# A change to a kernel

A Trainium2 kernel in Tile. Each change is traced through the code before it is run; then its result is given, and at the end why.

## The inputs

The reference program's inputs, by name, type and shape:

~~~text
x: float32 [32, 128, 128]
cond_1024: float32 [32, 128]
L0_cond_weight: float32 [128, 128]
L0_attn_W_qkv: float32 [128, 3072]
L0_attn_W_out: float32 [1024, 128]
L0_cond2_W_f: float32 [128, 128]
L0_cond2_b_f: float32 [128]
L0_cond2_W_i: float32 [128, 128]
L0_cond2_b_i: float32 [128]
L0_cond2_W_h: float32 [128, 128]
L0_cond2_b_h: float32 [128]
L0_ffn_cn_w1: float32 [128, 128]
L0_ffn_cn_b1: float32 [128]
L0_ffn_cn_w2: float32 [128, 64]
L0_ffn_cn_b2: float32 [64]
L0_ffn_cn_w3: float32 [64, 32]
L0_ffn_cn_b3: float32 [32]
L0_ffn_cn_w4: float32 [32, 1]
L0_ffn_cn_b4: float32 [1]
L0_ffn_gc_w1: float32 [128, 64]
L0_ffn_gc_b1: float32 [64]
L0_ffn_gc_w2: float32 [64, 32]
L0_ffn_gc_b2: float32 [32]
L0_ffn_gc_w3: float32 [32, 1]
L0_ffn_gc_b3: float32 [1]
L0_ffn_adaptive_range: float32 [1]
L1_cond_gate_w: float32 [384, 4]
L1_cond_gate_b: float32 [4]
L1_cond_time_w: float32 [128, 8]
L1_cond_time_b: float32 [8]
L1_cond_ew1: float32 [4, 128, 512]
L1_cond_eb1: float32 [4, 512]
L1_cond_ew2: float32 [4, 512, 128]
L1_cond_eb2: float32 [4, 128]
L1_cond_sw1: float32 [128, 512]
L1_cond_sb1: float32 [512]
L1_cond_sw2: float32 [512, 128]
L1_cond_sb2: float32 [128]
L1_attn_Wq: float32 [128, 128]
L1_attn_bq: float32 [128]
L1_attn_Wk: float32 [128, 128]
L1_attn_bk: float32 [128]
L1_attn_Wv: float32 [128, 128]
L1_attn_bv: float32 [128]
L1_attn_gamma: float32 [128]
L1_attn_beta: float32 [128]
L1_cond2_base_layer: float32 [128, 128]
L1_cond2_w1: float32 [128, 128]
L1_cond2_b1: float32 [128]
L1_cond2_w2: float32 [128, 2048]
L1_cond2_b2: float32 [2048]
L1_cond2_ln_g: float32 [128]
L1_cond2_ln_b: float32 [128]
L1_ffn_slot_init: float32 [64, 128]
L1_ffn_w1: float32 [256, 64]
L1_ffn_b1: float32 [64]
L1_ffn_w2: float32 [64, 64]
L1_ffn_b2: float32 [64]
L1_ffn_tau: float32 [1]
L1_ffn_Wih: float32 [384, 128]
L1_ffn_Whh: float32 [384, 128]
L1_ffn_bih: float32 [384]
L1_ffn_bhh: float32 [384]
L1_ffn_wq: float32 [128, 32]
L1_ffn_bq: float32 [32]
L1_ffn_wk: float32 [128, 32]
L1_ffn_bk: float32 [32]
L1_ffn_wv: float32 [128, 128]
L1_ffn_bv: float32 [128]
L1_ffn_ln_g: float32 [128]
L1_ffn_ln_b: float32 [128]
L1_ffn_wvp: float32 [128, 128]
L1_ffn_bvp: float32 [128]
L1_ffn_wo: float32 [128, 128]
L1_ffn_bo: float32 [128]
~~~

## The kernel

This version passes the check below. Parts that the changes do not touch are left out, as marked.

~~~python
import math
from contextlib import ExitStack
import numpy as np
import concourse.bacc as bacc
import concourse.bass as bass
import concourse.tile as tile
from concourse import mybir
from concourse.bass_utils import run_bass_kernel_spmd
F32 = mybir.dt.float32
BF16 = mybir.dt.bfloat16
U32 = mybir.dt.uint32
I32 = mybir.dt.int32
AF = mybir.ActivationFunctionType
ALU = mybir.AluOpType
AX = mybir.AxisListType
P = 128
B = 32
S = 128
D = 128
NT = B * S
CB = 4
CH = CB * S
NCH = NT // CH
NEG = -1e30
IMM = -3.0e38
LH = S // 3
def _rows(a):
    a = np.asarray(a)
    out = np.zeros((P, a.shape[1]), np.float32)
    out[: a.shape[0]] = a
    return out
def _col(v):
    v = np.asarray(v)
    return v.reshape(v.shape[0], 1)
def _rep(v, n=P):
    v = np.asarray(v).reshape(1, -1)
    return np.broadcast_to(v, (n, v.shape[1]))
def _const_causal():
    q, k = np.arange(P)[:, None], np.arange(P)[None, :]
    return np.where(k <= q, 0.0, NEG).astype(np.float32)
def _const_twist():
    t = np.zeros((P, P), np.float32)
    for j in range(P):
        t[(j + 64) % P, j] = 1.0 if j < 32 or j >= 96 else -1.0
    return t
def _const_headmask():
    p, j = np.arange(P)[:, None] % 32 // 8, np.arange(4)[None, :]
    return np.where(p == j, 1.0 / math.sqrt(8.0), 0.0).astype(np.float32)
def _const_rankmask():
    p, j = np.arange(P)[:, None] // 8, np.arange(16)[None, :]
    return (p == j).astype(np.float32)
def _const_reset():
    r = np.ones((P, CH), np.float32)
    r[:, ::S] = 0.0
    return r
def _const_before():
    e, j = np.arange(4)[:, None], np.arange(4)[None, :]
    return np.broadcast_to((j < e).astype(np.float32).reshape(1, 16), (2 * CB, 16))
EW = 512 + 512 + 4 + 1 + S
# ... lines 60 to 72 left out
def _packs(i):
    g = lambda n: np.asarray(i[n])
    f = lambda n: g("L1_ffn_" + n)
    cond = g("cond_1024")
    c = lambda n: g("L1_cond_" + n)
    n0 = lambda n: g("L0_ffn_" + n)
    base = [
        ("ident", np.eye(P, dtype=np.float32)),
# ... lines 81 to 92 left out
        ("cn_b2", _col(np.tile(n0("cn_b2"), 2))),
        ("cn_b3", _col(np.tile(n0("cn_b3"), 2))),
# ... lines 95 to 109 left out
        ("f_b1", _col(np.tile(f("b1"), 2))),
# ... lines 111 to 123 left out
    mix = [
# ... lines 125 to 130 left out
        ("cn_w3", np.tile(n0("cn_w3"), (2, 1))),
        ("cn_w4", np.tile(np.broadcast_to(n0("cn_w4"), (32, P)), (2, 1))),
# ... lines 133 to 137 left out
    moe = [
# ... lines 139 to 142 left out
        ("before", _const_before()),
        ("experts", _rep(np.arange(4, dtype=np.float32), 2 * CB)),
        ("row0", 4.0 * np.arange(P, dtype=np.float32)[:, None]),
        ("sw1", c("sw1")),
# ... lines 147 to 159 left out
    ffn = [
        ("f_w1a", f("w1")[:D]),
        ("f_w1b", np.tile(f("w1")[D:], (1, 2))),
        ("f_w2", np.tile(f("w2"), (2, 1))),
# ... lines 164 to 177 left out
class Staggered:
    def __init__(self, *lags):
        self.lags, self.items, self.t = lags, [], 0
    def push(self, *stages):
        self.items.append(stages)
        self._step()
    def _step(self):
        for k, lag in enumerate(self.lags):
            n = self.t - lag
            if 0 <= n < len(self.items) and k < len(self.items[n]) and self.items[n][k]:
                self.items[n][k]()
        self.t += 1
    def flush(self):
        for _ in range(max(self.lags)):
            self._step()
def program(ctx, tc, out, xT, packs, where):
    nc = tc.nc
    pinned = []
    class Pinned:
        def __init__(self, engine):
            self.engine = engine
        def __getattr__(self, name):
            f = getattr(self.engine, name)
            def call(*args, **kwargs):
                ins = f(*args, **kwargs)
                return tc.keep_in_program_order(ins) if pinned else ins
            return call
    V, G, A, T = Pinned(nc.vector), nc.gpsimd, nc.scalar, Pinned(nc.tensor)
    wpool = ctx.enter_context(tc.tile_pool(name="weights", bufs=1))
    psum = ctx.enter_context(tc.tile_pool(name="psum", bufs=1, space=bass.MemoryType.PSUM))
    small = ctx.enter_context(tc.tile_pool(name="small", bufs=1))
    loaded = {}
    def load(name, pool, eng):
        ap = packs[name]
        t = pool.tile([P, ap.shape[1]], F32, tag="w_" + name, name="w_" + name)
        n = ap.shape[1]
        step = 2048
        for c0 in range(0, n, step):
            c1 = min(n, c0 + step)
            eng.dma_start(t[:, c0:c1], ap[:, c0:c1])
        loaded[name] = t
    def w(name):
        pack, rows, c0, n = where[name]
        return loaded[pack][:rows, c0 : c0 + n]
    RING = "AABBBCCC"
    turn = {"all": 0, "scores": 0}
    short = []
    def bank(tag):
        return psum.tile([P, 512], F32, tag="ps" + tag, name="ps", bufs=RING.count(tag))
    def ps():
        if short:
            return bank("C")
        turn["all"] += 1
        return bank(RING[(turn["all"] - 1) % 8])
    def ps_scores():
        turn["scores"] += 1
        return bank(RING[(turn["scores"] - 1) % 5])
    def mm(out_, lhsT, rhs, start=True, stop=True):
        T.matmul(out_, lhsT=lhsT, rhs=rhs, start=start, stop=stop)
    def inner(ap, n):
        return ap.unsqueeze(2).to_broadcast([ap.shape[0], ap.shape[1], n])
    def outer(ap, n):
        return ap.unsqueeze(1).to_broadcast([ap.shape[0], n, ap.shape[1]])
    def tt(eng, out_, a, b, op):
        eng.tensor_tensor(out_, a, b, op)
    X = wpool.tile([P, NT], F32, tag="X", name="X")
    load("base", wpool, nc.sync)
    for g in range(NCH):
        (nc.sync if g % 2 else nc.scalar).dma_start(X[:, bass.ts(g, CH)], xT[:, bass.ts(g, CH)])
    def col(g):
        return X[:, bass.ts(g, CH)]
    def b3(ap):
        return ap.rearrange("p (b s) -> p b s", s=S)
# ... lines 251 to 254 left out
    def stile(shape, name):
        return small.tile(shape, F32, tag=name, name=name)
    def rstd_of(var, shape, name, eps):
        t = stile(shape, name)
        V.tensor_scalar(t, var, eps, None, ALU.add)
        A.activation(t, t, AF.Sqrt)
        V.reciprocal(t, t)
        return t
# ... lines 263 to 282 left out
    def act(*args, **kwargs):
        return tc.keep_in_program_order(A.activation(*args, **kwargs))
    silu_c = stile([P, B], "silu_c")
    mpool = ctx.enter_context(tc.tile_pool(name="mixs", bufs=2))
    with (
        tc.tile_pool(name="a0w", bufs=1) as aw,
        tc.tile_pool(name="a0", bufs=2) as pool,
    ):
# ... lines 291 to 297 left out
        ident16 = wpool.tile([P, P], BF16, tag="ident16", name="ident16")
        V.tensor_copy(ident16, ident)
        causal16 = aw.tile([P, P], BF16, tag="causal16", name="causal16")
        V.tensor_copy(causal16, causal)
        zeros = wpool.tile([P, S], F32, tag="zeros", name="zeros")
        G.memset(zeros, 0.0)
        def const(name, src, scale):
            t = stile([P, 1], name)
            V.tensor_scalar(t, src, scale, None, ALU.mult)
            return t
# ... lines 308 to 312 left out
        def modulated(g):
            bs = slice(g * CB, (g + 1) * CB)
            xs = pool.tile([P, CH], F32, tag="xs", name="xs", bufs=1)
            tt(G, b3(xs), b3(col(g)), inner(ysT[:, bs], S), ALU.mult)
            p = ps()
            mm(p, w("cond_w"), xs)
            hTs[g] = pool.tile([P, CH], F32, tag="hT", name="hT")
            tt(V, b3(hTs[g]), b3(p), inner(dT[:, bs], S), ALU.mult)
        def projections(h):
            g, u = h // 2, h % 2
            qks[h], vs[h] = {}, {}
            def qk(i):
                c0 = (4 * u + i // 2) * P + (i % 2) * 1024
                p = ps()
                mm(p, w_qkv[:, c0 : c0 + P], hTs[g])
                t = pool.tile([P, CH], F32, tag="qk", name="qk", bufs=16)
                act(t, p, AF.Copy, scale=1.0 if i % 2 else 0.125)
                qks[h][i] = t
            def vv(b):
                c0 = 2048 + u * 512
                p = ps()
                mm(p, hTs[g][:, bass.ts(b, S)], w_qkv[:, c0 : c0 + 512])
                t = pool.tile([P, 8, 64], F32, tag="v", name="v", bufs=8)
                act(t, p.rearrange("p (h d) -> p h d", d=64), AF.Copy)
                vs[h][b] = t
            return [lambda i=i: qk(i) for i in range(8)] + [lambda b=b: vv(b) for b in range(4)]
        def unit(h, b):
            g = h // 2
            cs = bass.ts(b, S)
            at = {}
            if b == 0:
                oTs[h] = pool.tile([P, 4, CH], F32, tag="oT", name="oT")
            def scores():
# ... lines 346 to 352 left out
                s = pool.tile([P, 8, S], F32, tag="s_sb", name="s_sb", bufs=5)
                nm = pool.tile([P, 8], F32, tag="s_max", name="s_max", bufs=5)
# ... lines 355 to 359 left out
                sm = pool.tile([P, 8], F32, tag="s_sum", name="s_sum", bufs=5)
                half = pool.tile([P, 8, 64], F32, tag="s_half", name="s_half")
# ... lines 362 to 367 left out
            def turned():
                pT = pool.tile([P, 8, S], F32, tag="pT", name="pT", bufs=3)
                for par in range(2):
                    p = ps()
                    for i in range(4):
                        T.transpose(p[:, bass.ts(i, S)], at["s"][:, 4 * par + i, :], ident)
                    if par:
                        V.tensor_copy(pT[:, 4:8], b3(p))
                    else:
                        act(pT[:, 0:4], b3(p), AF.Copy)
                at["pT"] = pT
            def values():
                p = ps()
                for i in range(4):
                    for par in range(2):
                        mm(p[64 * par : 64 * par + 64, bass.ts(i, S)], vs[h][b][:, 2 * i + par, :], at["pT"][:, 4 * par + i, :])
                V.tensor_copy(oTs[h][:, :, cs], b3(p))
            def projected():
                u = h % 2
                p = ps()
                for m in range(4):
                    mm(p, w_out[:, bass.ts(4 * u + m, D)], oTs[h][:, m, :], start=(m == 0), stop=(m == 3))
                tt(V, col(g), col(g), p, ALU.add)
            return [scores, turned, values] + ([projected] if b == CB - 1 else [])
        Fs = {}
        def recurrence(g, three):
            bs = slice(g * CB, (g + 1) * CB)
            F = mpool.tile([P, CH], F32, tag="F", name="F", bufs=3)
            I, C, R = three
# ... lines 397 to 408 left out
            for k in range(2):
                V.reciprocal(R[:, bass.ts(k, CH // 2)], R[:, bass.ts(k, CH // 2)])
            yield
            tt(V, F, F, R, ALU.mult)
# ... lines 413 to 427 left out
        def twisted(g0, cyc, turned):
# ... lines 429 to 432 left out
            def first():
                at["h1"] = []
                for g in gs:
                    p = ps()
                    mm(p, w("cn_w1"), Fs[g])
                    h1 = mpool.tile([P, CH], F32, tag="h1", name="h1")
                    act(h1, p, AF.Gelu, bias=w("cn_b1"))
                    at["h1"].append(h1)
                if cyc == 0:
                    gct = mpool.tile([P, nb], F32, tag="gct", name="gct")
# ... lines 443 to 447 left out
                    at["g1"] = mpool.tile([64, nb], F32, tag="g1", name="g1")
                    act(at["g1"], p[:64, :nb], AF.Gelu, bias=w("gc_b1"))
            def second():
                p = ps()
                for k in range(2):
                    mm(p[64 * k : 64 * k + 64], w("cn_w2"), at["h1"][k])
                at["h2"] = mpool.tile([P, CH], F32, tag="h2", name="h2", bufs=1)
                act(at["h2"], p, AF.Gelu, bias=w("cn_b2"))
                if cyc == 0:
                    p = ps()
                    mm(p[:32, :nb], w("gc_w2"), at["g1"])
                    at["g2"] = mpool.tile([32, nb], F32, tag="g2", name="g2")
                    act(at["g2"], p[:32, :nb], AF.Gelu, bias=w("gc_b2"))
            def third():
# ... lines 462 to 465 left out
                at["h3"] = mpool.tile([64, CH], F32, tag="h3", name="h3", bufs=1)
                act(at["h3"], p[:64], AF.Gelu, bias=w("cn_b3"))
                if cyc == 0:
                    p = ps()
                    mm(p[:, :nb], w("gc_w3"), at["g2"])
                    tg = mpool.tile([P, nb], F32, tag="tg", name="tg")
                    act(tg, p[:, :nb], AF.Tanh, bias=hb3, scale=0.5)
                    cBs[g0] = mpool.tile([P, nb], F32, tag="cB", name="cB")
                    V.tensor_scalar(cBs[g0], tg, ar7, 0.1, ALU.mult, ALU.add)
            def fourth():
# ... lines 476 to 479 left out
                for k, g in enumerate(gs):
                    th = mpool.tile([P, CH], F32, tag="th", name="th")
# ... lines 482 to 484 left out
                    F, TF = Fs[g], turned[k]
                    if cyc == 0:
                        p = ps()
                        mm(p, w("twist"), F)
                        TF = p
                    if cyc < 2:
                        v = mpool.tile([P, CH], F32, tag="h1", name="v")
                        tt(G, v, th, F, ALU.mult)
                    tt(V, th, th, TF, ALU.mult)
                    tt(G if k else V, F, F, th, ALU.add)
                    if cyc < 2:
                        tt(V if cyc == 0 else G, turned[k], TF, v, ALU.subtract)
                    if cyc == 2:
                        tt(G, col(g), col(g), Fs[g], ALU.add)
# ... lines 499 to 501 left out
        def routed(g0):
            nb = 2 * CB
            bs = slice(g0 * CB, g0 * CB + nb)
            def rt(shape, name, dt=F32):
                return mpool.tile(shape, dt, tag="r_" + name, name="r_" + name, bufs=1)
            seg = rt([P, 3, nb], "seg")
            x3 = X[:, g0 * CH : (g0 + 2) * CH].rearrange("p (b s) -> p b s", s=S)
            for k, (s0, s1) in enumerate(((0, LH), (LH, 2 * LH), (2 * LH, S))):
                V.tensor_reduce(seg[:, k, :], x3[:, :, s0:s1], AX.X, ALU.add)
# ... lines 511 to 553 left out
            hotx = rt([nb, 2, 4], "hotx")
            tt(V, hotx, hot, outer(w("experts"), 2), ALU.mult)
            V.tensor_reduce(pick[:, 0:2], hotx, AX.X, ALU.add)
            tt(V, hotx, hot, outer(gl, 2), ALU.mult)
# ... lines 558 to 564 left out
            rows = small.tile([P, 2, nb], U32, tag=f"rows{g0}", name="rows")
# ... lines 566 to 579 left out
                    V,
                    xab[:, k].rearrange("p b r -> p r b"),
                    p[:, bass.ts(k, 256)].rearrange("p (r b) -> p r b", b=B),
                    inner(w("a_b2")[:, 8 * k : 8 * k + 8], B),
                    ALU.add,
                )
            p = ps()
            for k in range(2):
                T.transpose(
                    p[:, bass.ts(k, P)], xab[:, 1, 16 * k : 16 * k + 16, :].rearrange("p b r -> p (b r)"), ident
                )
            V.tensor_copy(xbT, p[:, :256].rearrange("p (k d) -> p k d", d=P))
            smean = stile([P, 1], "smean")
            V.tensor_reduce(smean, w("f_slotT"), AX.X, ALU.add)
            V.tensor_scalar(smean, smean, 1.0 / NS, None, ALU.mult)
            p = ps()
            mm(p[:, 0:1], w("f_w1b"), smean)
            tt(V, cb1, p[:, 0:1], w("f_b1"), ALU.add)
            V.tensor_scalar(itau, w("f_tau"), -1.0, None, ALU.mult)
            tt(V, itau, itau, w("f_tau"), ALU.max)
            V.tensor_scalar(itau, itau, 0.1, None, ALU.add)
            V.reciprocal(itau, itau)
            V.tensor_scalar(b2t, w("f_b2"), itau, None, ALU.mult)
            tt(V, bg, w("f_bih"), w("f_bhh"), ALU.add)
            V.tensor_scalar(bg, bg, 0.5, None, ALU.mult)
            p = ps()
            mm(p[:, :NS], w("f_whh")[:, 2 * P : 3 * P], w("f_slotT"))
            V.tensor_scalar(ghn, p[:, :NS], w("f_bhh")[:, 2:3], 0.5, ALU.add, ALU.mult)
            p = ps()
            mm(p[:, :P], w("f_wvpT"), w("f_wo"))
            V.tensor_copy(wvo, p[:, :P])
            bx = stile([P, P], "cw2")
            V.tensor_scalar(bx, ones, w("f_bvp"), None, ALU.mult)
            p = ps()
            mm(p[:, :P], bx, w("f_wo"))
            tt(V, bvo, p[:, :P], w("f_bo"), ALU.add)
        NS = 64
        xab = stile([P, 2, B, 8], "xab")
        xbT = stile([P, 2, P], "xbT")
        cb1 = stile([P, 1], "cb1")
        itau = stile([P, 1], "itau")
        b2t = stile([P, NS], "b2t")
        bg = stile([P, 3], "bg")
        ghn = stile([P, NS], "ghn")
        wvo = stile([P, P], "wvo")
        bvo = stile([P, P], "bvo")
        cBs = {}
        NH = 2 * NCH
        modulated(0)
        for piece in projections(0):
            piece()
        pipe = Staggered(0, 3, 4, 5)
        turned = {}
        running = []
        for h in range(NH + 1):
            pieces = projections(h + 1) if h + 1 < NH else []
            for b in range(CB):
                if h < NH:
                    pipe.push(*unit(h, b))
                else:
                    pipe.push()
                for gen in list(running):
                    if next(gen, gen) is gen:
                        running.remove(gen)
                if b == 1 and 3 <= h < NH and h % 2 == 1:
                    gen = recurrence((h - 3) // 2, [pool.tile([P, CH], F32, tag="rec%d" % i, name="rec", bufs=1) for i in range(3)])
                    next(gen)
                    running.append(gen)
                if b == 0 and h % 2 == 0 and h + 2 < NH:
                    modulated(h // 2 + 1)
                work = []
                k = h - 6
                if b == 2 and k >= 0 and k % 4 < 3:
                    if k % 4 == 0:
                        turned = [pool.tile([P, CH], F32, tag="tw%d" % i, name="tw", bufs=1) for i in range(2)]
                    work = twisted(2 * (k // 4), k % 4, turned)
                    if h == NH:
                        prepared()
                if b == 3 and 0 <= k < NH - 6 and k % 4 == 2:
                    running.append(routed(2 * (k // 4)))
                for i in range(4):
                    if work:
                        work[i]()
                    if i < 3 and pieces:
                        pieces[3 * b + i]()
        pipe.push()
    with tc.tile_pool(name="l1", bufs=1) as pool:
        hmask = w("hmask")
        V1 = []
        for i in range(2 * CB):
            v = pool.tile([P, 16, 32], F32, tag=f"v{i}", name="v1")
            G.memset(v[:, :, 8:32], 0.0)
            G.memset(v[:, :, 8:9], 1.0)
            V1.append(v)
        XMs, Rs, MVs, prep = {}, {}, {}, {}
        short.append(True)
        def experts(g):
            xm = XMs[g] = pool.tile([P, CH], F32, tag="xm", name="xm", bufs=3)
            rows, wB = picks[g - g % 2]
            at = {}
            def shared(k):
                p = bank("B")
                mm(p, w("sw1")[:, bass.ts(k, P)], col(g))
                hid = pool.tile([P, CH], F32, tag="he", name="hid", bufs=5)
                act(hid, p, AF.Gelu_apprx_tanh, bias=w("sb1")[:, k : k + 1])
                if k == 0:
                    at["p"] = bank("A")
                mm(at["p"], w("sw2")[:, bass.ts(k, D)], hid, start=(k == 0), stop=(k == 3))
                if k == 3:
                    act(xm, at["p"], AF.Identity, bias=w("sb2"))
            def chosen(i):
                b, r = i // 2, i % 2
                k = g % 2 * CB + b
                cs = bass.ts(b, S)
                if i % 4 == 0:
                    at["y"] = bank("A")
                y = at["y"][:, bass.ts(i % 4, S)]
                ew = pool.tile([P, EW], F32, tag="ew", name="ew", bufs=5)
                G.indirect_dma_start(ew, None, table, bass.IndirectOffsetOnAxis(ap=rows[:, r, k : k + 1], axis=0))
                p = bank("B")
                for j in range(4):
                    mm(p[:, bass.ts(j, S)], ew[:, bass.ts(j, P)], col(g)[:, cs])
                he = pool.tile([P, 4, S], F32, tag="he", name="he", bufs=5)
                for j in range(4):
                    act(he[:, j, :], p[:, bass.ts(j, S)], AF.Gelu_apprx_tanh, bias=ew[:, 1024 + j : 1025 + j])
                for j in range(4):
                    mm(y, ew[:, 512 + j * P : 512 + (j + 1) * P], he[:, j, :], start=(j == 0), stop=(j == 3))
                t = pool.tile([P, S], F32, tag="ye", name="ye", bufs=3)
                V.scalar_tensor_tensor(t, y, ew[:, 1028:1029], ew[:, 1029:EW], ALU.add, ALU.mult)
                V.scalar_tensor_tensor(xm[:, cs], t, wB[:, r, k : k + 1], xm[:, cs], ALU.mult, ALU.add)
            return [lambda k=k: shared(k) for k in range(4)] + [lambda i=i: chosen(i) for i in range(8)]
        def attention_inputs(g):
            xm = XMs[g]
            p = ps()
            mm(p, w("wq"), xm)
            qT = pool.tile([P, CH], F32, tag="qT", name="qT", bufs=2)
            act(qT, p, AF.Relu, bias=w("bq"))
            p = ps()
            mm(p, w("wk"), xm)
            kT = pool.tile([P, CH], F32, tag="kT", name="kT", bufs=2)
            act(kT, p, AF.Relu, bias=w("bk"))
            vf = mpool.tile([P, CB, D], F32, tag="h3", name="vf", bufs=1)
            qm = pool.tile([P, CB], F32, tag="qm", name="qm", bufs=2)
            for k in range(2):
                p = ps()
                p3 = p[:, : 2 * (D + 1)].rearrange("p (b d) -> p b d", d=D + 1)
                for e in range(2):
                    mm(p3[:, e], xm[:, bass.ts(2 * k + e, S)], w("wv"))
                tt(V, vf[:, 2 * k : 2 * k + 2], p3[:, :, 0:D], outer(w("bv"), 2), ALU.add)
                V.tensor_scalar(qm[:, 2 * k : 2 * k + 2], p3[:, :, D], 0.0, None, ALU.not_equal)
            for b in range(CB):
                act(V1[g % 2 * CB + b][:, :, 0:8], vf[:, b].rearrange("p (h d) -> p h d", d=8), AF.Relu)
            p = ps()
            mm(p, ones, xm)
            mask = mpool.tile([P, CB, S], F32, tag="h3", name="mask", bufs=1)
            V.tensor_scalar(mask, b3(p), 0.0, NEG, ALU.is_equal, ALU.mult)
            mask16 = pool.tile([P, CB, S], BF16, tag="mask16", name="mask16", bufs=2)
            tt(G, mask16, mask, outer(causal, CB), ALU.add)
            p = ps()
            for b in range(CB):
                T.transpose(p[:, bass.ts(b, S)], xm[:, bass.ts(b, S)], ident)
            R = Rs[g] = pool.tile([P, CB, D], F32, tag="R", name="R", bufs=2)
            act(R, b3(p), AF.Copy)
            MVs[g] = pool.tile([P, CB, 2], F32, tag="mv", name="mv", bufs=2)
            prep[g] = qT, kT, mask16, qm
        def attention(g, b):
            cs = bass.ts(b, S)
            qT, kT, mask16, qm = prep[g]
            at = {}
            def masks(hg):
                if hg == 0:
                    at["km"] = pool.tile([P, 4, S], F32, tag="km", name="km")
                    tt(G, at["km"], outer(kT[:, cs], 4), inner(hmask, S), ALU.mult)
                    at["p"] = []
                p = ps_scores()
                mm(p, ident16, outer(mask16[:, b], 4), stop=False)
                at["p"].append(p)
            def scores():
                for hg in range(4):
                    r = slice(32 * hg, 32 * hg + 32)
                    mm(at["p"][hg], qT[r, cs], at["km"][r].rearrange("p j s -> p (j s)"), start=False)
            def highest(hg):
                if hg == 0:
                    at["nm"] = pool.tile([P, 16], F32, tag="s1max", name="s1max", bufs=2)
                V.tensor_reduce(at["nm"][:, bass.ts(hg, 4)], b3(at["p"][hg]), AX.X, ALU.max, negate=True)
            def weights(hg):
                if hg == 0:
                    at["s"] = pool.tile([P, 16, S], F32, tag="s1", name="s1", bufs=2)
                for j in range(4):
                    h = 4 * hg + j
                    act(at["s"][:, h, :], at["p"][hg][:, bass.ts(j, S)], AF.Exp, bias=at["nm"][:, h : h + 1])
            def turned(hg):
                p = at["t", hg] = ps()
                for j in range(4):
                    T.transpose(p[:, bass.ts(j, S)], at["s"][:, 4 * hg + j, :], ident)
            def kept(hg):
                if hg == 0:
                    at["pT"] = pool.tile([P, 16, S], F32, tag="p1T", name="p1T", bufs=2)
                p = at["t", hg]
                if hg % 2:
                    act(at["pT"][:, bass.ts(hg, 4)], b3(p), AF.Copy)
                else:
                    V.tensor_copy(at["pT"][:, bass.ts(hg, 4)], b3(p))
            def values():
                p = at["v"] = ps()
                for hg in range(4):
                    for j in range(4):
                        h = 4 * hg + j
                        mm(p[32 * j : 32 * j + 32, bass.ts(hg, S)], V1[g % 2 * CB + b][:, h, :], at["pT"][:, h, :])
            def valued():
                oS = mpool.tile([P, 4, S], F32, tag="th", name="oS")
                act(oS, b3(at["v"]), AF.Copy)
                at["o"] = oS
            def normed():
                p = ps()
                for hg in range(4):
                    T.transpose(p[:, bass.ts(hg, P)], at["o"][:, hg, :], ident)
                po = p.rearrange("p (h d) -> p h d", d=32)
                r = pool.tile([P, 16], F32, tag="rsum1", name="rsum1", bufs=2)
                V.reciprocal(r, po[:, :, 8])
                V.tensor_scalar(r, r, qm[:, b : b + 1], None, ALU.mult)
                o = pool.tile([P, 16, 8], F32, tag="o1", name="o1", bufs=2)
                tt(V, o, po[:, :, 0:8], inner(r, 8), ALU.mult)
                Rb = Rs[g][:, b, :]
                tt(G, Rb, Rb, o.rearrange("p h d -> p (h d)"), ALU.add)
            return dict(
                masks=masks, scores=scores, highest=highest, weights=weights, turned=turned, kept=kept,
                values=values, valued=valued, normed=normed,
            )
        def root_of(var, name, eps):
            shape = [P, var.shape[1]]
            v, y, t = (pool.tile(shape, F32, tag=name + k, name=name, bufs=2) for k in "vyt")
            V.tensor_scalar(v, var, eps, None, ALU.add)
            V.tensor_scalar(t.bitcast(I32), v.bitcast(I32), 1, None, ALU.arith_shift_right)
            V.tensor_scalar(y.bitcast(I32), t.bitcast(I32), -1.0, float(0x5F3759DF), ALU.mult, ALU.add)
            for _ in range(3):
                tt(V, t, y, y, ALU.mult)
                V.scalar_tensor_tensor(t, t, -0.5, v, ALU.mult, ALU.mult)
                V.scalar_tensor_tensor(y, t, 1.5, y, ALU.add, ALU.mult)
            return y
        XCs, XNs, HSs, ALs, SIs, RZs, SNs, TKs, Ys, ATs = ({} for _ in range(10))
        W4 = CB * NS
        def s4(ap):
            return ap.rearrange("p (b s) -> p b s", s=NS)
        def after_attention(g):
            R, mv = Rs[g], MVs[g]
            for b in range(CB):
                st = pool.tile([P, 6], F32, tag="st", name="st", bufs=2)
                V.bn_stats(st, R[:, b, :])
                V.bn_aggr(mv[:, b, :], st)
            rs = root_of(mv[:, :, 1], "rs", 1e-8)
            nm = pool.tile([P, CB], F32, tag="nmr", name="nmr", bufs=2)
            V.scalar_tensor_tensor(nm, mv[:, :, 0], -1.0, rs, ALU.mult, ALU.mult)
            yield
            for b in range(CB):
                act(R[:, b, :], R[:, b, :], AF.Identity, scale=rs[:, b : b + 1], bias=nm[:, b : b + 1])
            yield
            p = ps()
            for b in range(CB):
                T.transpose(p[:, bass.ts(b, S)], R[:, b, :], ident)
            V.scalar_tensor_tensor(col(g), p, w("gamma"), col(g), ALU.mult, ALU.add)
            yield
            k = g // 4
            p = ps()
            mm(p, xab[:, 0, 16 * k : 16 * k + 16, :].rearrange("p b r -> p (b r)"), col(g))
            um = mpool.tile([P, CH], F32, tag="h1", name="um")
            u0 = CB * (g % 4)
            tt(V, b3(um), b3(p), inner(w("umask")[:, u0 : u0 + CB], S), ALU.mult)
            yield
            p = ps()
            mm(p, w("a_base"), col(g), stop=False)
            mm(p, xbT[:, k, :], um, start=False)
            xc = XCs[g] = mpool.tile([P, CH], F32, tag="F", name="xc", bufs=3)
            tt(V, xc, col(g), p, ALU.add)
            yield
            if g % 2:
                HSs[g // 2] = ps()
                for k in range(2):
                    mm(HSs[g // 2][NS * k : NS * k + NS], w("f_w1a"), XCs[g - 1 + k])
            xn = XNs[g] = pool.tile([P, CB, D + 1], F32, tag="xn", name="xn", bufs=2)
            G.memset(xn[:, :, D : D + 1], 1.0)
            p = ps()
            for b in range(CB):
                T.transpose(p[:, bass.ts(b, S)], xc[:, bass.ts(b, S)], ident)
            act(xn[:, :, 0:D], b3(p), AF.Copy)
        def hidden(r):
            p = HSs[r]
            HSs[r] = mpool.tile([P, CH], F32, tag="h2", name="hs", bufs=1)
            act(HSs[r], p, AF.Gelu, bias=cb1)
        def routes_top(g):
            e = slice(g % 2 * NS, g % 2 * NS + NS)
            hs = HSs[g // 2]
            p = ps()
            for b in range(CB):
                mm(p[:, bass.ts(b, NS)], hs[e, bass.ts(b, S)], w("f_w2")[e])
            lg = pool.tile([P, CB, NS], F32, tag="lg", name="lg", bufs=2)
            p3 = p[:, : CB * NS].rearrange("p (b s) -> p b s", s=NS)
            V.scalar_tensor_tensor(lg, p3, itau, outer(b2t, CB), ALU.mult, ALU.add)
            m8 = pool.tile([P, CB, 8], F32, tag="m8", name="m8", bufs=2)
            mr = pool.tile([P, CB, NS], F32, tag="mr", name="mr", bufs=2)
            ALs[g] = lg, mr
            for b in range(CB):
                V.max(m8[:, b, :], lg[:, b, :])
                V.match_replace(mr[:, b, :], m8[:, b, :], lg[:, b, :], IMM)
            tt(V, mr, mr, lg, ALU.not_equal)
            tt(V, lg, lg, m8[:, :, 0:1].to_broadcast([P, CB, NS]), ALU.subtract)
        def routes_exp(r):
            for g in (2 * r, 2 * r + 1):
                lg, mr = ALs[g]
                act(lg, lg, AF.Exp)
        def routes(g):
            lg, mr = ALs[g]
            tt(V, lg, lg, mr, ALU.mult)
            sm = pool.tile([P, CB], F32, tag="smr", name="smr")
            V.tensor_reduce(sm, lg, AX.X, ALU.add)
            V.reciprocal(sm, sm)
            al = pool.tile([P, CB, NS], F32, tag="al", name="al", bufs=2)
            tt(V, al, lg, inner(sm, NS), ALU.mult)
            yield
            xn = XNs[g]
            p = ps()
            for q in range(2):
                for e in range(2):
                    b = 2 * q + e
                    mm(p[64 * e : 64 * e + 64, q * (D + 1) : (q + 1) * (D + 1)], al[:, b, :], xn[:, b, :])
            p3 = p[:, : 2 * (D + 1)].rearrange("p (q d) -> p q d", d=D + 1)
            rd = pool.tile([P, 2], F32, tag="rd", name="rd")
            V.tensor_scalar(rd, p3[:, :, D], 1e-8, None, ALU.add)
            V.reciprocal(rd, rd)
            si = pool.tile([P, 2, D], F32, tag="si", name="si")
# ... lines 910 to 913 left out
            alT = ATs[g] = pool.tile([P, 2, S], F32, tag="alT", name="alT", bufs=2)
# ... lines 915 to 919 left out
            siT = SIs[g] = pool.tile([P, W4], F32, tag="siT", name="siT", bufs=2)
            act(siT, p[:, :W4], AF.Copy)
        def slots_new(g):
# ... lines 923 to 928 left out
            rz = pool.tile([P, 2, W4], F32, tag="rz", name="rz", bufs=2)
# ... lines 930 to 936 left out
            n = pool.tile([P, W4], F32, tag="n", name="n", bufs=2)
# ... lines 938 to 942 left out
            sn = SNs[g] = pool.tile([P, W4], F32, tag="sn", name="sn", bufs=2)
# ... lines 944 to 947 left out
            for k, (wt, bt) in enumerate((("f_wq", "f_bq"), ("f_wk", "f_bk"))):
                mm(p[:32, bass.ts(k, W4)], w(wt), sn)
                t = pool.tile([32, W4], F32, tag=wt, name="slot_qk")
                act(t, p[:32, bass.ts(k, W4)], AF.Identity, bias=w(bt))
                qk.append(t)
            p = ps()
            for b in range(CB):
                mm(p[:64, bass.ts(b, D)], sn[:, bass.ts(b, NS)], w("f_wv"))
            sv = pool.tile([64, CB, D], F32, tag="svs", name="svs", bufs=2)
# ... lines 957 to 964 left out
            p3 = p[:, : 2 * NS].rearrange("p (q s) -> p q s", s=NS)
            m = pool.tile([P, 2], F32, tag="sl_max", name="sl_max", bufs=2)
            V.tensor_reduce(m, p3, AX.X, ALU.max)
            s = pool.tile([P, 2, NS], F32, tag="sl_s", name="sl_s", bufs=2)
            tt(V, s, p3, inner(m, NS), ALU.subtract)
            TKs[g] = s, m, sv
        def slots_exp(r):
            for g in (2 * r, 2 * r + 1):
                act(TKs[g][0], TKs[g][0], AF.Exp, scale=float(32 ** -0.5))
        def slots_told(g):
            s, m, sv = TKs[g]
            sn = SNs[g]
            V.tensor_reduce(m, s, AX.X, ALU.add)
            V.reciprocal(m, m)
            tt(V, s, s, inner(m, NS), ALU.mult)
            yield
            p = ps()
            for q in range(2):
                T.transpose(p[:64, bass.ts(q, P)], s[:, q, :], ident)
            pT = pool.tile([64, 2, P], F32, tag="sl_pT", name="sl_pT")
            act(pT, p[:64, : 2 * P].rearrange("p (q s) -> p q s", s=P), AF.Copy)
            yield
            p = ps()
            for q in range(2):
                qs = bass.ts(q, D)
                mm(p[:, qs], sn[:, bass.ts(q, P)], ident, stop=False)
                for e in range(2):
                    es = slice(64 * e, 64 * e + 64)
                    mm(p[es, qs], pT[:, q, es], sv[:, 2 * q + e, :], start=False)
            y = Ys[g] = pool.tile([P, 2, D], F32, tag="y", name="y", bufs=2)
            act(y, p[:, : 2 * D].rearrange("p (q d) -> p q d", d=D), AF.Copy)
            yield
            mv = pool.tile([P, 2, 2], F32, tag="ymv", name="ymv", bufs=2)
            for q in range(2):
                st = pool.tile([P, 6], F32, tag="st", name="st", bufs=2)
                V.bn_stats(st, y[:, q, :])
                V.bn_aggr(mv[:, q, :], st)
            rs = root_of(mv[:, :, 1], "rsy", 1e-5)
            for q in range(2):
                V.tensor_scalar(y[:, q, :], y[:, q, :], mv[:, q, 0:1], rs[:, q : q + 1], ALU.subtract, ALU.mult)
            yield
            p = ps()
            for q in range(2):
                T.transpose(p[:, bass.ts(q, P)], y[:, q, :], ident)
            ot = mpool.tile([P, CB, D], F32, tag="h1", name="ot")
            p4 = ps()
            for b in range(CB):
                T.transpose(p4[:, bass.ts(b, S)], col(g)[:, bass.ts(b, S)], ident)
            act(ot, b3(p4), AF.Copy)
            yT = pool.tile([P, 2 * P], F32, tag="yT", name="yT")
            act(yT, p[:, : 2 * P], AF.Identity, scale=w("f_ln_g"), bias=w("f_ln_b"))
            yield
            p = ps()
            for q in range(2):
                mm(p[:, bass.ts(q, D)], yT[:, bass.ts(q, P)], wvo)
            sv = pool.tile([P, 2, D], F32, tag="sv", name="sv")
            tt(V, sv, p[:, : 2 * D].rearrange("p (q d) -> p q d", d=D), outer(bvo, 2), ALU.add)
            yield
            two = [ps(), ps()]
            for q in range(2):
                for e in range(2):
                    es = slice(64 * e, 64 * e + 64)
                    mm(two[e][:, bass.ts(q, D)], ATs[g][es, q, :], sv[es, q, :])
            for e in range(2):
                o3 = ot.rearrange("p (q e) d -> p q e d", e=2)[:, :, e, :]
                t3 = two[e][:, : 2 * D].rearrange("p (q d) -> p q d", d=D)
                tt(V, o3, o3, t3, ALU.add)
            nc.sync.dma_start(out[g * CB : (g + 1) * CB].rearrange("b s d -> s b d"), ot)
        def beta_added(g):
            G.tensor_scalar(col(g), col(g), w("beta"), None, ALU.add)
        def last_recurrence():
            three = [pool.tile([P, CH], F32, tag=t, name="rec", bufs=2) for t in ("qT", "kT", "R")]
            return recurrence(NCH - 1, three)
        TURN, NP = 24 + 2 * CB, NCH // 2
        END = TURN * NP
        plan = {}
        def at(i, f, *args):
            plan.setdefault(i, []).append((f, args))
        at(2, last_recurrence)
        for cyc in range(3):
            for k in range(4):
                at(7 + 6 * cyc, lambda cyc=cyc, k=k: twisted_steps(cyc)[k]())
        at(24, routed, NCH - 4)
        at(26, routed, NCH - 2)
        steps_of, last_turned = {}, []
        def twisted_steps(cyc):
            if cyc == 0 and cyc not in steps_of:
                t = pool.tile([P, 16, S], F32, tag="s1", name="tw", bufs=2).rearrange("p h s -> p (h s)")
                last_turned.extend([t[:, 0:CH], t[:, CH : 2 * CH]])
            if cyc not in steps_of:
                steps_of[cyc] = twisted(NCH - 2, cyc, last_turned)
            return steps_of[cyc]
        for r in range(NP):
            a, c = 2 * r, 2 * r + 1
            t = TURN * r
            at(t + 13, attention_inputs, a)
            at(t + 24, beta_added, a)
            at(t + 24, beta_added, c)
            t += TURN
            at(t + 0, after_attention, a)
            at(t + 2, after_attention, c)
            at(t + 8, hidden, r)
            at(t + 9, routes_top, a)
            at(t + 10, routes_top, c)
            at(t + 13, routes_exp, r)
            at(t + 14, routes, a)
            at(t + 15, routes, c)
            at(t + 18, slots_new, a)
            at(t + 19, slots_new, c)
            at(t + 25, slots_exp, r)
            t += 26 if r == NP - 2 else TURN + 5
            at(t, slots_told, a)
            at(t + (1 if r == NP - 2 else 2), slots_told, c)
        line = []
        def advance(item=None, between=None):
            line.append(item)
            w1, t1, v1, n1 = (line[-k] if k <= len(line) else None for k in (2, 3, 4, 5))
            def do(it, name, *args):
                if it:
                    it[name](*args)
            pinned.append(True)
            do(item, "masks", 0)
            do(w1, "highest", 0)
            do(w1, "highest", 1)
            do(t1, "turned", 0)
            do(w1, "weights", 0)
            do(t1, "kept", 0)
            do(t1, "turned", 1)
            do(t1, "turned", 2)
            do(w1, "highest", 2)
            do(t1, "kept", 1)
            do(w1, "weights", 1)
            do(t1, "kept", 2)
            if between:
                between()
            do(item, "masks", 1)
            do(t1, "turned", 3)
            do(w1, "highest", 3)
            do(v1, "values")
            do(item, "masks", 2)
            do(w1, "weights", 2)
            do(item, "masks", 3)
            do(v1, "valued")
            do(item, "scores")
            do(w1, "weights", 3)
            do(t1, "kept", 3)
            do(n1, "normed")
            pinned.pop()
        running = []
        def steps(i):
            for gen in list(running):
                if next(gen, gen) is gen:
                    running.remove(gen)
            for f, args in plan.get(i, []):
                gen = f(*args)
                if gen is not None and next(gen, gen) is not gen:
                    running.append(gen)
        for i in range(END + 2 * TURN):
            r, k = i // TURN, i % TURN
            if k < 3 and 1 <= r <= NP:
                advance()
            if k >= 24 and r < NP:
                b = k - 23
                advance(attention(2 * r + b // CB, b % CB) if b < 2 * CB else None, lambda: steps(i))
                if k == 24:
                    attention_inputs(2 * r + 1)
                continue
            if k == 0 and r < NP:
                pieces = experts(2 * r) + experts(2 * r + 1)
            if k < 24 and r < NP:
                pieces[k]()
            steps(i)
            if k == 23 and r < NP:
                advance(attention(2 * r, 0))
def build(inputs):
    nc = bacc.Bacc("TRN2", target_bir_lowering=False, num_devices=1)
    x = np.asarray(inputs["x"])
    arrays = {"in_xT": np.ascontiguousarray(x.transpose(2, 0, 1).reshape(D, NT))}
    where = {}
    for pack, parts in _packs(inputs).items():
        c0 = 0
        cols = []
        for name, a in parts:
            where[name] = (pack, a.shape[0], c0, a.shape[1])
            c0 += a.shape[1]
            cols.append(_rows(a))
        arrays["in_" + pack] = np.concatenate(cols, axis=1)
    args = {
        n: nc.dram_tensor(n, a.shape, mybir.dt.from_np(a.dtype), kind="ExternalInput").ap() for n, a in arrays.items()
    }
    out = nc.dram_tensor("out_x", (B, S, D), F32, kind="ExternalOutput").ap()
    with tile.TileContext(nc) as tc, ExitStack() as ctx:
        packs = {n[3:]: ap for n, ap in args.items() if n != "in_xT"}
        program(ctx, tc, out, args["in_xT"], packs, where)
    return nc, arrays
def kernel(**inputs):
    nc, arrays = build(inputs)
    r = run_bass_kernel_spmd(nc, [arrays], core_ids=[0])
    return r.results[0]["out_x"]
~~~

## The check

Each version is built for the chip and then run in the instruction-level simulator with its race detector on. The run must end, and the outputs must be finite and agree with the reference within bounds. A version can fail by a data race, a semaphore race, a deadlock, NaN or inf, wrong values, a read of memory that it has not written, or a refusal by the build. The simulator fills memory that was never written with NaN and refuses most reads of bytes that still belong to an earlier tile. Tile gives a tile its slot at its first write; tiles of one tag take their slots in the order in which the code first writes them, while other ready work may be reordered; a deadlock over slots is found when the kernel is built. The race detector takes semaphore waits and drains, with what follows from them, as order. Queue order serves between TensorE's matmuls and transposes, except in the row-tile case below; on another engine it does not order a compute instruction's write after an earlier compute instruction's read, whatever the distance. It also counts as data races, when nothing orders them, two engines on one PSUM bank and 32-partition quadrant, reads included; two matmuls from different row tiles of one tiling mode into one bank and quadrant; and two Pool instructions in which different Q7 cores both read or both write the same 16 partitions, the cores being counted from each operand's start partition. A wait on an engine's compute instruction covers its earlier compute instructions. Most reads of SBUF or PSUM bytes last written under another tensor's name are refused, padding included.

## Change 1, to the kernel above

~~~diff
--- before.py
+++ after.py
@@ -677,11 +677,15 @@
             xm = XMs[g] = pool.tile([P, CH], F32, tag="xm", name="xm", bufs=3)
             rows, wB = picks[g - g % 2]
             at = {}
-            def shared(k):
+            def shared_in(k):
                 p = bank("B")
                 mm(p, w("sw1")[:, bass.ts(k, P)], col(g))
-                hid = pool.tile([P, CH], F32, tag="he", name="hid", bufs=5)
+                hid = at["hid", k] = pool.tile([P, CH], F32, tag="he", name="hid", bufs=5)
                 act(hid, p, AF.Gelu_apprx_tanh, bias=w("sb1")[:, k : k + 1])
+            def shared(k):
+                if k:
+                    shared_in(k)
+                hid = at["hid", k]
                 if k == 0:
                     at["p"] = bank("A")
                 mm(at["p"], w("sw2")[:, bass.ts(k, D)], hid, start=(k == 0), stop=(k == 3))
@@ -707,7 +711,7 @@
                 t = pool.tile([P, S], F32, tag="ye", name="ye", bufs=3)
                 V.scalar_tensor_tensor(t, y, ew[:, 1028:1029], ew[:, 1029:EW], ALU.add, ALU.mult)
                 V.scalar_tensor_tensor(xm[:, cs], t, wB[:, r, k : k + 1], xm[:, cs], ALU.mult, ALU.add)
-            return [lambda k=k: shared(k) for k in range(4)] + [lambda i=i: chosen(i) for i in range(8)]
+            return [lambda: shared_in(0)] + [lambda k=k: shared(k) for k in range(4)] + [lambda i=i: chosen(i) for i in range(8)]
         def attention_inputs(g):
             xm = XMs[g]
             p = ps()
@@ -790,11 +794,12 @@
                 oS = mpool.tile([P, 4, S], F32, tag="th", name="oS")
                 act(oS, b3(at["v"]), AF.Copy)
                 at["o"] = oS
-            def normed():
-                p = ps()
+            def back():
+                p = at["n"] = ps()
                 for hg in range(4):
                     T.transpose(p[:, bass.ts(hg, P)], at["o"][:, hg, :], ident)
-                po = p.rearrange("p (h d) -> p h d", d=32)
+            def normed():
+                po = at["n"].rearrange("p (h d) -> p h d", d=32)
                 r = pool.tile([P, 16], F32, tag="rsum1", name="rsum1", bufs=2)
                 V.reciprocal(r, po[:, :, 8])
                 V.tensor_scalar(r, r, qm[:, b : b + 1], None, ALU.mult)
@@ -804,7 +809,7 @@
                 tt(G, Rb, Rb, o.rearrange("p h d -> p (h d)"), ALU.add)
             return dict(
                 masks=masks, scores=scores, highest=highest, weights=weights, turned=turned, kept=kept,
-                values=values, valued=valued, normed=normed,
+                values=values, valued=valued, back=back, normed=normed,
             )
         def root_of(var, name, eps):
             shape = [P, var.shape[1]]
@@ -1062,7 +1067,7 @@
             at(t + 24, beta_added, c)
             t += TURN
             at(t + 0, after_attention, a)
-            at(t + 2, after_attention, c)
+            at(t + 3, after_attention, c)
             at(t + 8, hidden, r)
             at(t + 9, routes_top, a)
             at(t + 10, routes_top, c)
@@ -1076,9 +1081,9 @@
             at(t, slots_told, a)
             at(t + (1 if r == NP - 2 else 2), slots_told, c)
         line = []
-        def advance(item=None, between=None):
+        def advance(item=None, between=()):
             line.append(item)
-            w1, t1, v1, n1 = (line[-k] if k <= len(line) else None for k in (2, 3, 4, 5))
+            w1, t1, v1, b1, n1 = (line[-k] if k <= len(line) else None for k in (2, 3, 4, 5, 6))
             def do(it, name, *args):
                 if it:
                     it[name](*args)
@@ -1095,11 +1100,12 @@
             do(t1, "kept", 1)
             do(w1, "weights", 1)
             do(t1, "kept", 2)
-            if between:
-                between()
+            for f in between:
+                f()
             do(item, "masks", 1)
             do(t1, "turned", 3)
             do(w1, "highest", 3)
+            do(n1, "normed")
             do(v1, "values")
             do(item, "masks", 2)
             do(w1, "weights", 2)
@@ -1108,7 +1114,7 @@
             do(item, "scores")
             do(w1, "weights", 3)
             do(t1, "kept", 3)
-            do(n1, "normed")
+            do(b1, "back")
             pinned.pop()
         running = []
         def steps(i):
@@ -1121,21 +1127,25 @@
                     running.append(gen)
         for i in range(END + 2 * TURN):
             r, k = i // TURN, i % TURN
-            if k < 3 and 1 <= r <= NP:
+            if r < NP and k == 0:
+                pieces = [experts(2 * r), experts(2 * r + 1)]
+            if r < NP and k in (0, 12):
+                piece = iter(pieces[k // 12])
+                next(piece)()
+            if k < 4 and 1 <= r <= NP:
                 advance()
             if k >= 24 and r < NP:
                 b = k - 23
-                advance(attention(2 * r + b // CB, b % CB) if b < 2 * CB else None, lambda: steps(i))
+                between = [lambda: steps(i)]
                 if k == 24:
-                    attention_inputs(2 * r + 1)
+                    between.append(lambda: attention_inputs(2 * r + 1))
+                advance(attention(2 * r + b // CB, b % CB) if b < 2 * CB else None, between)
                 continue
-            if k == 0 and r < NP:
-                pieces = experts(2 * r) + experts(2 * r + 1)
-            if k < 24 and r < NP:
-                pieces[k]()
+            if r < NP:
+                if k == 23:
+                    advance(attention(2 * r, 0))
+                next(piece)()
             steps(i)
-            if k == 23 and r < NP:
-                advance(attention(2 * r, 0))
 def build(inputs):
     nc = bacc.Bacc("TRN2", target_bir_lowering=False, num_devices=1)
     x = np.asarray(inputs["x"])
~~~

### Trace

1. Hunks in order.
 - `shared_in(k)` is split from `shared(k)`: bank tag B, `he` tile kept in `at["hid", k]`.
 - The `experts` list has 13 pieces instead of 12.
 - `normed` is split: `back` writes a `ps()` tile (tag C) into `at["n"]`, and `normed` reads it.
 - The dict gains `back`.
 - `after_attention(c)` moves from t+2 to t+3.
 - `advance` has six line positions (`b1`, `n1`), and `between` becomes a list.
 - `normed` moves to before `values`, and `back` goes last.
 - Main loop: the first piece of each half is issued early at k = 0 and 12; tail advances run for k < 4; `attention_inputs(2r+1)` moves into `between`; at k = 23 `advance(attention(2r, 0))` now comes before the piece and `steps(i)`.

2. Piece counts. NT = 4096, CH = 512, so NCH = 8, NP = 4, and TURN = 24 + 8 = 32. At k = 0, `piece = iter(pieces[0])` and one `next` give `shared_in(0)`. The calls at k = 0..11 then give shared 0..3 and chosen 0..7, which makes 13. The other half does the same: k = 12 gives `shared_in(0)` and shared 0, k = 15 gives shared 3, k = 16 chosen 0, k = 20 chosen 4, k = 23 chosen 7. No iterator runs out. For k > 0, `shared(k)` calls `shared_in(k)` first, and `at["hid", 0]` is set by the early call. Every hidden tile has its writer.

3. Is `normed` complete before its readers? Item b is pushed at k = 23 + b. Its `highest` and `weights` follow one advance later, then `turned`, `values`, `back` and `normed`. Item 3 is pushed at 26 and normed at 31, before `after_attention(a)` at the next k = 0. Item 7 is pushed at 30, with back at k = 2 and normed at k = 3. The advance at k = 3 precedes `steps(i)`, which starts `after_attention(c)` at t+3. This closes on `k < 4` together with `at(t + 3, ...)`.

4. Does `hidden` at t+8 find `HSs`? The generator for c starts at t+3; its sixth segment, holding `HSs[g // 2] = ps()`, runs at t+8. `steps` runs `running` before `plan`, so the bank is written before `hidden` reads it. `XCs[a]` comes from t+4 and `XCs[c]` from t+7, and `F` has three slots. Nothing is missing.

5. Tag C has three slots (`RING = "AABBBCCC"`), and `at["n"]` now lives into the next advance. There `turned(0)` takes a second slot and `kept(0)` frees it; `turned(1)` and `turned(2)` take the two others, and `kept(1)` and `kept(2)` free them before `between`. `between` then has two slots left. In `slots_told`, `p` with `p4`, or the pair `two`, uses just two. `HSs` is live only around k = 8, when `back` holds nothing. The printed lines show no shortage of C.

6. `attention_inputs(2r+1)` inside `between` at k = 24: `prep[2r+1]` is first read when `attention(2r+1, 0)` is called at k = 27. `XMs[2r+1]` gets its last write in chosen 7 at k = 23. That order holds in the code.

7. Now the k = 23 move. The new order is
 `advance(attention(2 * r, 0))`, then `next(piece)()`, which is chosen(7) of group 2r+1.
 That piece uses `y = at["y"]`, an A bank taken at chosen(4) by `if i % 4 == 0: at["y"] = bank("A")`. Chosen 4 to 7 all write and read this tile, so its release waits for the `V.scalar_tensor_tensor(t, y, ...)` of chosen(7), which the code now places after the advance. Through the whole advance, `y` holds one of the two A banks.

8. What does the advance take? The item's `masks(0)` to `masks(3)` each call `ps_scores()`, which walks AABBB. All four tiles stay live until `weights`, one advance later. Suppose the ring stands at 0, giving A, A, B, B:
 - `masks(0)` takes the second A.
 - `masks(1)` needs a third A. It must wait for `y`, since item 0's own A tile is freed only by `weights(0)` at k = 24.
 - `masks(2)` and `masks(3)` take B tiles. Their `mm(p, ident16, ...)` goes through `T`, and `pinned` is non-empty, so `tc.keep_in_program_order(ins)` holds them behind the `masks(1)` matmul.

9. Could chosen(7) be scheduled ahead to free `y`? Its TensorE work is not pinned, so it might move. Its first matmul, however, writes `p = bank("B")`. Tiles of one tag are first written in code order, so that B tile must follow the B tiles of `masks(2)` and `masks(3)`. A free third B bank does not help.
 The chain is therefore: `masks(1)` waits for the release of `y`; that waits for chosen(7)'s vector read; that waits for its matmuls into `y`, its `he` and its `p`; `p` waits for the first writes of `masks(2)` and `masks(3)`; those are held behind `masks(1)`. This is a cycle.

10. Does the finding depend on the ring's start? `unit`'s `scores` is partly left out and may call `ps_scores`, so let the first round's item 0 start at s. Each round makes 8 × 4 = 32 calls, which moves the start by 2 mod 5. The four rounds start at s, s+2, s+4 and s+1.
 Start 0 (AABB) closes the cycle. Start 4 (B, A, A, B) does too: `masks(2)` waits for `y`, and chosen(7)'s B tile follows `masks(3)`, which is pinned after `masks(2)`.
 Starts 1 and 2 ask for only one A, so `y` does not block them. Start 3 (BBAA) leaves chosen(7) a B tile with no pinned write blocked before it.
 The four starts omit only s+3, so at least one of 0 and 4 always occurs. With s = 0 it is round 0.

11. Was this absent before? The old loop ran `pieces[k]()` at k = 23 before `advance`, so in code order `y` had its last read before any score tile was taken. At k = 0 the new early `shared_in(0)` takes only a B tile, which its own `act` frees, and the tail advances have `item` None and take no score banks. Only k = 23 is affected.

12. Weighing. The piece counts, generator timing and C banks hold up. The A and B slot cycle at k = 23 comes from printed lines and is met on every schedule that keeps the pinned order and the tag order. The builder finds it before any run. The forecast is a deadlock over PSUM slots.

Verdict before the run: it deadlocks (chance of passing: 5 in 100).

### Result

The version deadlocked.

~~~text
DeadlockException: Deadlock detected!
Tile xn_8454 (needed by I-8455, InstMemset from kernel.py::865) is waiting for a slot of tag 'xn' (without tag= or offset=, a tile's tag is its name) of pool 'l1' (bufs=2); all of that tag's slots are held by xn_6969, xn_7059.
Tile km_5951 (needed by I-5952, InstTensorTensor from kernel.py::242) is waiting for a slot of tag 'km' (without tag= or offset=, a tile's tag is its name) of pool 'l1' (bufs=1); all of that tag's slots are held by km_5916.
Tile ps_5920 (needed by I-5921, InstMatmult from kernel.py::202) is waiting for a slot of tag 'psA' of pool 'psum' (bufs=2); all of that tag's slots are held by ps_5852, ps_5918.
Tile ew_7035 (needed by I-7038, InstDMACopy from kernel.py::702) is waiting for a slot of tag 'ew' (without tag= or offset=, a tile's tag is its name) of pool 'l1' (bufs=5); all of that tag's slots are held by ew_5930, ew_6918, ew_6948, ew_6983, ew_7008.
If the tiles on a line above must be live at the same time, raise bufs= for their tag or give some of them another tag.
  line 1171, in kernel: nc, arrays = build(inputs)
  line 1166, in build: with tile.TileContext(nc) as tc, ExitStack() as ctx:
~~~

## Trying a fix

Steps 7 to 9 found this fault, with start 0 of step 10. `ps_5920`, of tag `psA` (bufs=2), is the tile of `masks(1)`; the holders are `ps_5852`, which is `y`, and `ps_5918`, of `masks(0)`. A repair must put `chosen(7)` before the k = 23 advance.

~~~diff
--- before.py
+++ after.py
@@ -1143,7 +1143,7 @@
                 continue
             if r < NP:
+                next(piece)()
                 if k == 23:
                     advance(attention(2 * r, 0))
-                next(piece)()
             steps(i)
 def build(inputs):
~~~

With `next(piece)()` first, the last read of `y` and the B tile of `chosen(7)` precede every score tile of that advance, so no ring start closes the cycle. The advance still comes before `steps(i)`, whose printed code takes C banks only. The remaining risk is tag C: `at["n"]` leaves `between` two of its three slots, and parts of `slots_new`, `routes` and `routed` are left out. The printed generators fit, so a pass is likelier than not. Chance of passing: 82 in 100.

The patched version passed the check.

The pass confirms that `chosen(7)` ahead of the advance lets the build finish, and that tag C suffices as the changed code uses it; it was not run on a chip. The patch cures the fault by code order alone. The "must" before the patch is too strong: the run shows that this order is one repair, not that it is the only one. It gives up placing the score matmuls ahead of `chosen(7)`; they stay ahead of `steps(i)`. The run does not test the `normed` and `k < 4` hunks singly.

## Why change 1 failed

The deciding rule is the check's: tiles of one tag are first written in the order in which the code writes them. Here it meets the two A slots of `RING` and the program order that `pinned` gives the score matmuls.

On a chip. The build stops while the instructions are being ordered, so no program exists and nothing reaches a chip.

The trace in hindsight. Steps 7 to 9 decided it and hold: `y` live across the moved advance, the third A request, and the B order that stops `chosen(7)` from overtaking. The message bears out start 0 of step 10, which was open because `unit`'s `scores` is partly left out.

Step 10's remark on starts 1 and 2 speaks of `y` alone. There the score tiles take all three B slots, so the B tile of `chosen(7)` waits for a `weights` of the next advance. Both use `act`, which keeps program order, and the calls of `chosen(7)` come first in code. By that reading those starts close a cycle too; neither was run.

The first build stopped on A and left step 5's count of the C banks open. The patched version passed with the same use of tag C, which agrees with it.

To carry over. When a change moves a block ahead of the last reader of a tile whose tag the block also takes, in PSUM or SBUF, count that tag's live slots through the block. Then check whether the reader can still go first, or is held by a tag that the block writes first or by a kept program order.
